# A change to a kernel

A Trainium2 kernel in Tile for eight cores. Each change is traced through the code before it is run; then its result is given, and at the end why.

## The inputs

From the reference program:

~~~python
kernel_name = 'mk_pixart_resid_d2_seqx_r8_2afe81'
~~~

The reference program's inputs, by name, type and shape, before any split over the cores:

~~~text
x: bfloat16 [2, 512, 128]
ctx_1024: bfloat16 [2, 77, 128]
condB_tau: bfloat16 [2]
fside_BxS2_0: bfloat16 [2, 77]
L0_xcond_Wq: bfloat16 [128, 128]
L0_xcond_bq: bfloat16 [128]
L0_xcond_Wk: bfloat16 [128, 128]
L0_xcond_bk: bfloat16 [128]
L0_xcond_Wv: bfloat16 [128, 128]
L0_xcond_bv: bfloat16 [128]
L0_xcond_Wo: bfloat16 [128, 128]
L0_xcond_bo: bfloat16 [128]
L0_ffn_gate_W: bfloat16 [8, 128]
L0_ffn_gate_b: bfloat16 [8]
L0_ffn_wi_W: bfloat16 [512, 128]
L0_ffn_wi_b: bfloat16 [512]
L0_ffn_wo_W: bfloat16 [128, 512]
L0_ffn_wo_b: bfloat16 [128]
L0_ffn_lora_A: bfloat16 [8, 4, 128]
L0_ffn_lora_B: bfloat16 [8, 512, 4]
L1_xcond_Wq: bfloat16 [128, 128]
L1_xcond_bq: bfloat16 [128]
L1_xcond_Wk: bfloat16 [128, 128]
L1_xcond_bk: bfloat16 [128]
L1_xcond_Wv: bfloat16 [128, 128]
L1_xcond_bv: bfloat16 [128]
L1_xcond_Wo: bfloat16 [128, 128]
L1_xcond_bo: bfloat16 [128]
L1_ffn_switch_w: bfloat16 [128, 8]
L1_ffn_switch_b: bfloat16 [8]
L1_ffn_w1: bfloat16 [8, 128, 512]
L1_ffn_b1: bfloat16 [8, 512]
L1_ffn_w2: bfloat16 [8, 512, 128]
L1_ffn_b2: bfloat16 [8, 128]
~~~

## The kernel

This version passes the check below.

~~~python
from contextlib import ExitStack
import ml_dtypes
import numpy as np
import concourse.bass as bass
from concourse import mybir
BF = mybir.dt.bfloat16
F32 = mybir.dt.float32
ACT = mybir.ActivationFunctionType
ALU = mybir.AluOpType
AX = mybir.AxisListType
H, SK, D, NE, F = 16, 77, 128, 8, 512
SP_ = 80
GROUPS = [(0, 320, 0, 4), (320, 480, 4, 6), (800, 480, 10, 6)]
CHUNKS = [(0, 1), (2, 3), (4, 5), (6, 7), (8, 9)]
GROUP_OF = [0, 1, 1, 2, 2]
C = 130
def input_shard_spec():
    return {
        "x": ("core_a", ("core_b", "hbm"), None),
        "ctx_1024": ("core_a", None, None),
        "condB_tau": ("core_a",),
        "fside_BxS2_0": ("core_a", None),
    }
def _constants():
    bf = ml_dtypes.bfloat16
    p = np.arange(128)
    col = np.arange(1280)
    head, key = col // SP_, col % SP_
    oh = ((p[:, None] - 1 == head[None, :]) & (key < SK)[None, :])
    bm = np.zeros((128, 10, 128), bool)
    for j in range(10):
        row = 128 * j + p
        bm[:, j, :] = (row[:, None] // SP_ == p[None, :] // 8) & (row % SP_ < SK)[:, None]
    c = np.zeros((128, C + 257), np.float32)
    c[:, 0:128] = np.eye(128) - 1.0 / 128
    c[:, 129] = 1.0 / 128
    c[:, C:C + 128] = oh[:, 256:384]
    c[:, C + 128:C + 256] = oh[:, 768:896]
    root = np.float32(np.sqrt(128e-5))
    c[0, C + 256] = np.float32(bf(root))
    c[1, C + 256] = root - c[0, C + 256]
    return oh.astype(bf), bm.reshape(128, 1280).astype(bf), c.astype(bf)
def kernel(tc, ins, outs):
    nc = tc.nc
    with ExitStack() as es:
        cp = es.enter_context(tc.sbuf_pool(name="const", bufs=1))
        pp = es.enter_context(tc.psum_pool(name="ps", bufs=1))
        with tc.manual_schedule():
            acc = body(tc, ins, cp, pp)
        every = cp.tile([64, 8, 2, D], BF, name="every")
        dst = outs[0][:, :, :].rearrange("b s d -> (b s) d").rearrange("(r h p b) d -> h p r (b d)", r=8, h=2, b=2)
        with tc.collective(replica_groups=[list(range(8))], shared_outs=[every[:]], sems=2) as cc:
            for h in range(2):
                cc.remote_dma_broadcast_einops(every[h * 32:(h + 1) * 32], acc[h * 64:(h + 1) * 64], remote_sem=cc.sems[h],
                                               repeat="R (p b) f -> S p R b f", sizes={"b": 2})
            for h in range(2):
                cc.wait_inc(cc.sems[h], 16, acquire=[every[h * 32:(h + 1) * 32]])
        for h in range(2):
            nc.sync.dma_start(out=dst[h], in_=every[h * 32:(h + 1) * 32].rearrange("p r b d -> p r (b d)"))
def body(tc, ins, cp, pp):
    nc = tc.nc
    V, A, P, T = nc.vector, nc.scalar, nc.gpsimd, nc.tensor
    def sb(shape, dt, n):
        return cp.tile(shape, dt, name=n)
    nb = [0]
    def bank(tag):
        nb[0] += 1
        return pp.tile([128, 512], F32, name=f"{tag}_{nb[0]}", tag=tag)
    def mm(o, l, r, start, stop):
        return T.matmul(o, l, r, start=start, stop=stop, skip_group_check=True)
    def dma(e, o, i):
        e.dma_start(out=o, in_=i)
    SPQ, ACQ, PQ = nc.sync, nc.scalar, nc.gpsimd
    oh_c, bm_c, c_c = (nc.inline_tensor(a, name=f"cst{i}") for i, a in enumerate(_constants()))
    W = {k: sb([128, D], BF, "n_" + k) for k in [f"L{i}_xcond_W{c}" for i in range(2) for c in "qkvo"]}
    x_b, ctx = sb([128, D], BF, "x_b"), sb([128, D], BF, "ctx")
    hm16, hmD, ohd = sb([128, H], BF, "hm16"), sb([128, 1280], BF, "hmD"), sb([128, 1280], BF, "ohd")
    bmD, cst = sb([128, 10, D], BF, "bmD"), sb([128, C + 257], BF, "cst")
    c0b, c1b = sb([128, 1], BF, "c0b"), sb([128, 6], BF, "c1b")
    rows = sb([128, 3, D], BF, "rows")
    ga, wi, wo = sb([128, D], BF, "ga"), sb([128, 4, D], BF, "wi"), sb([128, 128, 4], BF, "wo")
    bn, bn2 = sb([128, NE, 4, 4], BF, "bn"), sb([128, 4, NE, 4], BF, "bn2")
    bT = sb([128, 128, 4], BF, "bT")
    gbB, sbB = sb([128, 8], BF, "gbB"), sb([128, 8], BF, "sbB")
    b1 = sb([128, 128, 4], BF, "b1")
    b2z = sb([128, D], BF, "b2z")
    sw = sb([128, 8], BF, "sw")
    w1 = sb([128, NE, 128, 4], BF, "w1")
    w2 = sb([128, NE, 4, D], BF, "w2")
    ident = sb([128, 128], BF, "ident")
    ones_w = sb([128, 128], BF, "ones_w")
    zt = sb([128, 8, 128], BF, "zt")
    nm = [zt[:, g, :] for g in range(3)]
    msk, lt, gal, oh1, wd = (zt[:, g, :] for g in range(3, 8))
    cen = cst[:, 0:C]
    ctxT = sb([128, 3, SP_], BF, "ctxT")
    ks = [sb([128, SP_], BF, f"ks{i}") for i in range(2)]
    ones0 = ident[:, 0:1].broadcast_to([128, 128])
    wq1, xn2T = sb([128, D], BF, "wq1"), sb([128, D], BF, "xn2T")
    col = lambda k: ins[k][:].unsqueeze(1)
    row = lambda k: ins[k][:].unsqueeze(0)
    flat = lambda t: t.rearrange("p f c -> p (f c)")
    row3 = ohd[0:1, :].rearrange("p (h s) -> p h s", h=H)
    wz = sb([128, 128], BF, "wz")
    V.memset(wz[:], 0.0)
    V.memset(ones_w[:], 1.0)
    V.memset(ctx[64:128, :], 0.0)
    V.memset(rows[:], 0.0)
    V.memset(ohd[:], 0.0)
    V.memset(zt[:].rearrange("p a b -> p (a b)"), 0.0)
    V.memset(ctxT[:], 0.0)
    V.memset(ga[:], 0.0)
    eps = sb([128, 1], F32, "eps")
    V.memset(eps[:], 1e-5)
    for i in range(2):
        V.memset(ks[i][:, SK:], 0.0)
    for g in range(3):
        V.memset(nm[g][:, 0:1], 1.0)
    V.memset(msk[:, 32:33], 1.0)
    def spread(e, h0, hn):
        o = hmD[:, h0 * SP_:(h0 + hn) * SP_].rearrange("p (h s) -> p h s", s=SP_)
        i = hm16[:, h0:h0 + hn].unsqueeze(2).broadcast_to([128, hn, SP_])
        (e.copy if e is A else e.tensor_copy)(out=o, in_=i)
    A.preload_act_table_set("natural_log_exp_and_others")
    st, mv, rb0 = sb([128, 6], F32, "st"), sb([128, 2], F32, "mv"), sb([128, 1], BF, "rstd0")
    cen0 = sb([128, D], BF, "cen0")
    lnv = sb([128, 1], F32, "lnv0")
    dma(PQ, c0b[:], ins["condB_tau"][:].unsqueeze(0).broadcast_to([128, 1]))
    P.affine_select(out=ident[:], in_=ones_w[:], pattern=[[-1, 128]], compare_op=ALU.is_equal, fill=0.0, base=0, channel_multiplier=1)
    dma(SPQ, x_b[:], ins["x"][0])
    V.bn_stats(out=st[:], in_=x_b[:])
    V.bn_aggr(out=mv[:], in_=st[:])
    V.tensor_scalar(out=cen0[:], in0=ident[:], scalar1=1.0 / D, scalar2=None, op0=ALU.subtract)
    dma(PQ, row3[:, :, 0:SK], ins["fside_BxS2_0"][:, :].unsqueeze(1).broadcast_to([1, H, SK]))
    P.affine_select(out=hm16[:], in_=ones_w[:, 0:H], pattern=[[-8, H]], compare_op=ALU.is_ge, fill=0.0, base=0, channel_multiplier=1)
    P.affine_select(out=hm16[:], in_=hm16[:], pattern=[[8, H]], compare_op=ALU.is_ge, fill=0.0, base=7, channel_multiplier=-1)
    A.activation(out=lnv[:], in_=mv[:, 1:2], func=ACT.Ln, bias=eps[:], scale=1.0)
    A.activation(out=rb0[:], in_=lnv[:], func=ACT.Exp, scale=-0.5)
    spread(P, 0, 4)
    spread(P, 4, 6)
    dma(PQ, rows[0:1, 2, :], row("L1_xcond_bk"))
    dma(PQ, c1b[:, 0:1], col("L0_xcond_bo"))
    dma(PQ, c1b[:, 1:2], col("L0_xcond_bv"))
    P.memset(wd[0:1, 127:128], 1.0)
    P.memset(xn2T[:], 1.0)
    L = lambda k: dma(SPQ, W[k][:], ins[k][:, :])
    L("L0_xcond_Wk")
    dma(SPQ, ctx[0:SK, :], ins["ctx_1024"][0])
    L("L0_xcond_Wq")
    dma(SPQ, rows[0:1, 0, :], row("L0_xcond_bk"))
    dma(SPQ, rows[0:1, 1, :], row("L0_xcond_bq"))
    dma(SPQ, ohd[1:17, :], oh_c[1:17, :])
    L("L0_xcond_Wv")
    dma(SPQ, bmD[:].rearrange("p j d -> p (j d)"), bm_c[:, :])
    dma(SPQ, cst[:], c_c[:, :])
    L("L0_xcond_Wo")
    L("L1_xcond_Wk")
    dma(SPQ, wi[:], ins["L0_ffn_wi_W"][:, :].rearrange("(p c) d -> p c d", c=4))
    dma(SPQ, ga[0:32, :], ins["L0_ffn_lora_A"][:, :, :].rearrange("e r d -> (e r) d"))
    dma(SPQ, ga[32:40, :], ins["L0_ffn_gate_W"][:, :])
    L("L1_xcond_Wq")
    dma(SPQ, wq1[:, 127:128], col("L1_xcond_bq"))
    dma(SPQ, bn[:].rearrange("p e c r -> p e (c r)"), ins["L0_ffn_lora_B"][:, :, :].rearrange("e (p c) r -> p e (c r)", c=4))
    dma(SPQ, flat(wo[:]), ins["L0_ffn_wo_W"][:, :])
    dma(SPQ, gbB[:], ins["L0_ffn_gate_b"][:].unsqueeze(0).broadcast_to([128, 8]))
    P.memset(bT[:], 0.0)
    dma(SPQ, flat(bT[32:33]), ins["L0_ffn_wi_b"][:].unsqueeze(0))
    dma(SPQ, c1b[:, 2:3], col("L0_ffn_wo_b"))
    for k in ("Wv", "Wo"):
        L("L1_xcond_" + k)
    for i, k in enumerate(("L1_xcond_bv", "L1_xcond_bo")):
        dma(SPQ, c1b[:, 4 + i:5 + i], col(k))
    dma(SPQ, sw[:], ins["L1_ffn_switch_w"][:, :])
    dma(SPQ, sbB[:], ins["L1_ffn_switch_b"][:].unsqueeze(0).broadcast_to([128, 8]))
    def warm(b, n):
        for _ in range(n):
            mm(b[:, 0:128], wz[:], wz[:], True, True)
    def across(o, r, start=True):
        mm(o, r[:].broadcast_to([128, 128]), ident[:], start, True)
        return o
    class Attention:
        def __init__(self, i):
            self.i = i
            self.sc = [bank(f"sc{g}") for g in range(3)]
            self.pt = sb([128, 10, 128], BF, f"pt{i}")
            self.nmT = [sb([128, 128], BF, f"nmT{i}{g}") for g in range(3)]
        def bias(self, g):
            c0, cn, _, _ = GROUPS[g]
            mm(self.sc[g][:, 0:cn], ones0, ohd[:, c0:c0 + cn], True, False)
        def score(self, g, xT, km):
            c0, cn, _, _ = GROUPS[g]
            mm(self.sc[g][:, 0:cn], xT, km[:, c0:c0 + cn], self.i == 1, True)
        def top(self, g):
            c0, cn, h0, hn = GROUPS[g]
            V.tensor_reduce(out=nm[g][:, 1 + h0:1 + h0 + hn], in_=self.sc[g][:, 0:cn].rearrange("p (h s) -> p h s", s=SP_)[:, :, 0:SK],
                            axis=AX.X, op=ALU.max, negate=True)
        def st_begin(self):
            self.sct = {}
        def st_main(self, k, xT, km):
            self.sct[k] = bank(("st0", "st1", "sc1", "st2", "st0")[k])
            for n, j in enumerate(CHUNKS[k]):
                mm(self.sct[k][:, n * 128:(n + 1) * 128], km[:, j * 128:(j + 1) * 128], xT, n == 0, False)
        def nm_T(self, g, e):
            o = bank(f"sc{g}")[:, 0:128]
            mm(o, nm[g], ident[:], True, True)
            if e is A:
                A.copy(out=self.nmT[g][:], in_=o)
            else:
                V.tensor_copy(out=self.nmT[g][:], in_=o)
        def cross(self, k):
            g = GROUP_OF[k]
            mm(self.sct[k][:, 0:128], cst[:, C + (g - 1) * 128:C + g * 128], self.nmT[g - 1][:], False, False)
        def sub(self, k):
            for n, j in enumerate(CHUNKS[k]):
                mm(self.sct[k][:, n * 128:(n + 1) * 128], ohd[:, j * 128:(j + 1) * 128], self.nmT[GROUP_OF[k]][:], False, True)
        def exp(self, k):
            ch = CHUNKS[k]
            A.activation(out=self.pt[:, ch[0]:ch[-1] + 1, :].rearrange("p j t -> p (j t)"), in_=self.sct[k][:, 0:len(ch) * 128],
                         func=ACT.Exp, scale=float(8.0 ** -0.5))
        def sums(self, k):
            if k == 0:
                self.sm = bank("sc0")
            for j in CHUNKS[k]:
                mm(self.sm[:, 0:128], bmD[:, j, :], self.pt[:, j, :], j == 0, j == 9)
        def av(self, k):
            if k == 0:
                self.os = bank("sc2")
            for j in CHUNKS[k]:
                mm(self.os[:, 0:128], vbd[self.i][:, j, :], self.pt[:, j, :], j == 0, j == 9)
        def bias_out(self, S, ST, bo, bv):
            self.S, self.ST = S, ST
            bo, bv = bo.broadcast_to([128, 128]), bv.broadcast_to([128, 128])
            mm(S, bo, cen, False, False)
            mm(S, bv, woT[self.i][:], False, False)
            mm(ST, cen[:, 0:128], bo, False, False)
            mm(ST, woT[self.i][:, 0:128], bv, False, False)
        def finish(self):
            i = self.i
            ls, at = sb([128, 128], F32, f"ls{i}"), sb([128, 128], BF, f"at{i}")
            A.activation(out=self.sm[:, 128:256], in_=self.sm[:, 0:128], func=ACT.Ln)
            A.activation(out=ls[:], in_=self.sm[:, 128:256], func=ACT.Exp, scale=-1.0)
            V.tensor_tensor(out=at[:], in0=self.os[:, 0:128], in1=ls[:], op=ALU.mult)
            mm(self.S, at[:], woT[i][:], False, True)
            mm(self.ST, woT[i][:, 0:128], at[:], False, True)
    wkT = [sb([128, D], BF, f"wkT{i}") for i in range(2)]
    wvT = [sb([128, D], BF, f"wvT{i}") for i in range(2)]
    woT = [sb([128, C], BF, f"woT{i}") for i in range(2)]
    kbd = [sb([128, 1280], BF, f"kbd{i}") for i in range(2)]
    vun = [sb([128, 5, D], BF, f"vun{i}") for i in range(2)]
    vbd = [sb([128, 10, D], BF, f"vbd{i}") for i in range(2)]
    wqT, tau = sb([128, D], BF, "wqT"), sb([128, 1], F32, "tau")
    ctxTf = ctxT[:].rearrange("p r s -> p (r s)")
    def tr(o, src, w=128, start=True):
        mm(o[:, 0:w], src, ident[:] if w == 128 else cen, start, True)
        return o[:, 0:w]
    def key(i, b, evac=True):
        mm(b[:, 0:SK], wkT[i][:], ctxTf[:, 0:SK], i == 0, False)
        mm(b[:, 0:SK], rows[:, i * 2, :], ones_w[:, 0:SK], False, True)
        if evac:
            key_evac(i, b)
    def key_evac(i, b):
        V.tensor_scalar(out=ks[i][:, 0:SK], in0=b[:, 0:SK], scalar1=tau[:], scalar2=None, op0=ALU.mult)
    def key_bd(i, e, h0, hn):
        e.tensor_tensor(out=kbd[i][:, h0 * SP_:(h0 + hn) * SP_].rearrange("p (h s) -> p h s", s=SP_),
                        in0=ks[i][:].unsqueeze(1).broadcast_to([128, hn, SP_]),
                        in1=hmD[:, h0 * SP_:(h0 + hn) * SP_].rearrange("p (h s) -> p h s", s=SP_), op=ALU.mult)
    def value(i, o, j, start):
        off = (128 * j) % SP_
        mm(o, ctxTf[:, off:off + 128], wvT[i][:], start, True)
    def v_mask(i, e, j0, n):
        e.tensor_tensor(out=vbd[i][:, j0:j0 + n, :], in0=vun[i][:, j0 % 5:j0 % 5 + n, :], in1=bmD[:, j0:j0 + n, :], op=ALU.mult)
    xc0T, xn0T, xT, qT = sb([128, D], F32, "xc0T"), sb([128, D], BF, "xn0T"), sb([128, D], BF, "xT"), sb([128, D], BF, "qT")
    wb = bank("st2")
    warm(wb, 20)
    b_xT = tr(bank("x"), x_b[:])
    V.tensor_copy(out=xT[:], in_=b_xT)
    b_wk = tr(bank("sc0"), W["L0_xcond_Wk"][:])
    V.tensor_copy(out=wkT[0][:], in_=b_wk)
    warm(wb, 2)
    b_ctx = tr(bank("sc1"), ctx[:])
    b_xc = bank("x")[:, 0:128]
    mm(b_xc, cen0[:], xT[:], True, True)
    warm(wb, 1)
    b_r0 = across(bank("st1")[:, 0:128], rb0)
    A.copy(out=ctxT[:, 0, 0:SK], in_=b_ctx[:, 0:SK])
    A.copy(out=xc0T[:], in_=b_xc)
    b_wq = tr(bank("sc2"), W["L0_xcond_Wq"][:])
    V.tensor_copy(out=tau[:], in_=c0b[:])
    V.tensor_tensor(out=xn0T[:], in0=b_r0, in1=xc0T[:], op=ALU.mult)
    key(0, bank("st0"))
    A.copy(out=wqT[:], in_=b_wq)
    spread(A, 10, 6)
    warm(wb, 3)
    key_bd(0, V, 0, 4)
    b_q = bank("s")
    mm(b_q[:, 0:128], rows[:, 1, :], ones_w[:], True, False)
    mm(b_q[:, 0:128], wqT[:], xn0T[:], False, True)
    A.copy(out=qT[:], in_=b_q[:, 0:128])
    A.copy(out=ctxT[:, 1:3, 0:SK], in_=b_ctx[:, 0:SK].unsqueeze(1).broadcast_to([128, 2, SK]))
    warm(wb, 2)
    at0 = Attention(0)
    at0.bias(0)
    key_bd(0, V, 4, 6)
    key_bd(0, V, 10, 6)
    at0.score(0, qT[:], kbd[0])
    at0.top(0)
    at0.bias(1)
    at0.score(1, qT[:], kbd[0])
    at0.top(1)
    b_wv = tr(bank("x"), W["L0_xcond_Wv"][:])
    A.copy(out=wvT[0][:], in_=b_wv)
    at0.bias(2)
    at0.score(2, qT[:], kbd[0])
    at0.top(2)
    at0.nm_T(0, A)
    at0.st_begin()
    at0.st_main(0, qT[:], kbd[0])
    bv = bank("st2")
    for j in range(2):
        value(0, bv[:, j * 128:(j + 1) * 128], j, j == 0)
    A.copy(out=vun[0][:, 0:2, :].rearrange("p j d -> p (j d)"), in_=bv[:, 0:256])
    at0.st_main(1, qT[:], kbd[0])
    at0.nm_T(1, A)
    for j in range(2, 5):
        value(0, b_q[:, (j - 1) * 128:j * 128], j, False)
    V.tensor_copy(out=vun[0][:, 2:4, :].rearrange("p j d -> p (j d)"), in_=b_q[:, 128:384])
    at0.sub(0)
    at0.cross(1)
    at0.exp(0)
    b_w2 = bank("x")
    b_wk1 = tr(b_w2[:, 256:384], W["L1_xcond_Wk"][:])
    b_wo = tr(b_w2[:, 0:C], W["L0_xcond_Wo"][:], C, False)
    at0.nm_T(2, V)
    at0.sub(1)
    at0.exp(1)
    at0.st_main(2, qT[:], kbd[0])
    at0.sub(2)
    at0.exp(2)
    V.tensor_copy(out=vun[0][:, 4, :], in_=b_q[:, 384:512])
    v_mask(0, V, 0, 5)
    v_mask(0, P, 5, 3)
    v_mask(0, P, 8, 2)
    V.tensor_copy(out=wkT[1][:], in_=b_wk1)
    V.tensor_copy(out=woT[0][:], in_=b_wo)
    at0.st_main(3, qT[:], kbd[0])
    at0.cross(3)
    at0.st_main(4, qT[:], kbd[0])
    wiT, woc = sb([128, 4, 128], BF, "wiT"), sb([128, 4, C], BF, "woc")
    at0.sub(3)
    at0.exp(3)
    at0.sub(4)
    at0.exp(4)
    wq_r = W["L1_xcond_Wq"]
    V.tensor_tensor(out=wq1[:, 0:127], in0=wq_r[:, 0:127], in1=wq_r[:, 127:128].broadcast_to([128, 127]), op=ALU.subtract)
    at0.sums(0)
    at0.sums(1)
    at0.sums(2)
    S = bank("s")[:, 0:C]
    mm(S, xT[:], cen, True, False)
    mm(S[:, 128:129], ones_w[:], cst[:, C + 256:C + 257], False, False)
    bw = bank("sc1")
    def wi_T(c):
        mm(bw[:, c * 128:(c + 1) * 128], wi[:, c, :], ident[:], c == 0, c == 3)
    wi_T(0)
    wi_T(1)
    at0.sums(3)
    at0.av(0)
    at0.sums(4)
    P.tensor_copy(out=bn2[:], in_=bn[:].rearrange("p e c r -> p c e r"))
    for k in range(1, 5):
        at0.av(k)
    b_kg = bank("st1")
    mm(b_kg[:, 128:168], ga[:, :], ident[:, 0:40], True, True)
    key(1, b_kg, False)
    for c in (2, 3):
        wi_T(c)
    ST = bank("x")[:, 0:128]
    mm(ST, cen[:, 0:128], xT[:], True, False)
    at0.bias_out(S, ST, c1b[:, 0:1], c1b[:, 1:2])
    b_o = [bank("st2"), bank("sc1")]
    def wo_T(c):
        b_ = b_o[0] if c < 3 else b_o[1]
        mm(b_[:, (c % 3) * C:(c % 3 + 1) * C], wo[:, :, c], cen, c % 3 == 0, c >= 2)
    at0.finish()
    V.tensor_copy(out=gal[:, 0:40], in_=b_kg[:, 128:168])
    key_evac(1, b_kg)
    key_bd(1, P, 4, 6)
    key_bd(1, P, 10, 6)
    bb = bank("st0")
    for c in range(4):
        mm(bb[0:32, c * 128:(c + 1) * 128], bn2[:, c].rearrange("p e r -> p (e r)"), ident[:], c == 0, c == 3)
    A.copy(out=wiT[:].rearrange("p c d -> p (c d)"), in_=bw[:])
    def stats(n, *dts):
        sq, var, l = sb([128, 129], F32, "sq" + n), sb([128, 1], F32, "var" + n), sb([128, 1], F32, "lnv" + n)
        A.activation(out=sq[:], in_=S[:, 0:129], func=ACT.Square, scale=float(128.0 ** -0.5), accum_out=var[:])
        A.activation(out=l[:], in_=var[:], func=ACT.Ln)
        rs = [sb([128, 1], dt, f"rstd{n}{k}") for k, dt in enumerate(dts)]
        for r in rs:
            A.activation(out=r[:], in_=l[:], func=ACT.Exp, scale=-0.5)
        return rs
    xcT1, xnT1 = (sb([128, D], BF, n) for n in ("xcT1", "xnT1"))
    g1 = sb([128, 1280], BF, "g1")
    def g1_mm(g, b):
        c0, cn, _, _ = GROUPS[g]
        mm(b[:, 0:cn], wq1[:], kbd[1][:, c0:c0 + cn], True, False)
        mm(b[:, 0:cn], wd, ohd[:, c0:c0 + cn], False, True)
    def g1_evac(g, b, e):
        c0, cn, _, _ = GROUPS[g]
        (A.copy if e is A else e.tensor_copy)(out=g1[:, c0:c0 + cn], in_=b[:, 0:cn])
    rstd1, rb1 = stats("1", F32, BF)
    V.tensor_copy(out=xcT1[:], in_=ST)
    key_bd(1, V, 0, 4)
    bgl = bank("sc0")
    wo_T(0)
    mm(bgl[:, 0:40], xcT1[:], gal[:, 0:40], True, True)
    for c in range(1, 4):
        wo_T(c)
    b_r1 = across(b_o[1][:, 256:384], rb1, False)
    bga = bank("sc2")
    g1_mm(0, bga)
    low = sb([128, 32], F32, "low")
    lg0, mx0 = sb([128, 8], F32, "lg0"), sb([128, 1], F32, "mx0")
    V.scalar_tensor_tensor(out=lg0[:], in0=bgl[:, 32:40], scalar=rstd1[:], in1=gbB[:], op0=ALU.mult, op1=ALU.add)
    V.tensor_scalar(out=low[:], in0=bgl[:, 0:32], scalar1=rstd1[:], scalar2=None, op0=ALU.mult)
    V.tensor_reduce(out=mx0[:], in_=lg0[:], axis=AX.X, op=ALU.max)
    V.tensor_tensor(out=xnT1[:], in0=b_r1, in1=xcT1[:], op=ALU.mult)
    V.scalar_tensor_tensor(out=msk[:, 0:32].rearrange("p (e r) -> p e r", r=4), in0=lg0[:].unsqueeze(2).broadcast_to([128, 8, 4]),
                           scalar=mx0[:], in1=low[:].rearrange("p (e r) -> p e r", r=4), op0=ALU.is_ge, op1=ALU.mult)
    A.copy(out=bT[0:32].rearrange("p f c -> p c f"), in_=bb[0:32, :].rearrange("p (c f) -> p c f", c=4))
    A.copy(out=woc[:, 0:3, :].rearrange("p c d -> p (c d)"), in_=b_o[0][:, 0:3 * C])
    h0 = [bank("st1"), bank("st0")]
    hb = lambda c: h0[c // 2][:, c % 2 * 128:(c % 2 + 1) * 128]
    for c in (2, 3):
        mm(hb(c), wiT[:, c, :], xnT1[:], c % 2 == 0, False)
    b_m = tr(bank("sc0"), msk)
    for c in (0, 1):
        mm(hb(c), wiT[:, c, :], xnT1[:], c % 2 == 0, False)
    mm(S, c1b[:, 2:3].broadcast_to([128, 128]), cen, False, False)
    mm(ST, cen[:, 0:128], c1b[:, 2:3].broadcast_to([128, 128]), False, False)
    A.copy(out=lt[0:33, :], in_=b_m[0:33, :])
    A.copy(out=woc[:, 3, :], in_=b_o[1][:, 0:C])
    b_wv = tr(bank("st2"), W["L1_xcond_Wv"][:])
    V.tensor_copy(out=wvT[1][:], in_=b_wv)
    for c in (2, 3, 0, 1):
        mm(hb(c), bT[:, :, c], lt, False, c % 2 == 1)
    hT = sb([128, 4, 128], BF, "hT")
    for e, b_ in ((V, 1), (A, 0)):
        o, i_ = hT[:, 2 * b_:2 * b_ + 2, :].rearrange("p c t -> p (c t)"), h0[b_][:, 0:256]
        e.tensor_relu(out=o, in_=i_) if e is V else e.activation(out=o, in_=i_, func=ACT.Relu)
    bgb = bank("sc0")
    g1_mm(1, bgb)
    g1_evac(0, bga, V)
    g1_evac(1, bgb, V)
    for g in range(3):
        V.memset(nm[g][:, 0:1], 0.0)
    for c in (2, 3, 0, 1):
        mm(S, hT[:, c, :], woc[:, c, :], False, c == 1)
    for c in (3, 0, 1, 2):
        mm(ST, woc[:, c, 0:128], hT[:, c, :], False, c == 2)
    bgc = [bank("sc2"), bank("sc1")]
    for n in range(2):
        c0 = 800 + 240 * n
        mm(bgc[n][:, 0:240], wq1[:], kbd[1][:, c0:c0 + 240], True, False)
        mm(bgc[n][:, 0:240], wd, ohd[:, c0:c0 + 240], False, True)
    (rb2,) = stats("2", BF)
    bv, bv2 = bank("st2"), bank("st1")
    for j in range(4):
        value(1, bv[:, j * 128:(j + 1) * 128], j, j == 0)
    value(1, bv2[:, 256:384], 4, True)
    b_r2 = across(bank("st0")[:, 0:128], rb2)
    b_wo = tr(bv2, W["L1_xcond_Wo"][:], C, False)
    xcT2 = sb([128, D], F32, "xcT2")
    V.tensor_copy(out=xcT2[:], in_=ST)
    for n in range(2):
        V.tensor_copy(out=g1[:, 800 + 240 * n:1040 + 240 * n], in_=bgc[n][:, 0:240])
    V.tensor_tensor(out=xn2T[0:127, :], in0=b_r2[0:127], in1=xcT2[0:127, :], op=ALU.mult)
    A.copy(out=vun[1][:, 0:4, :].rearrange("p j d -> p (j d)"), in_=bv[:])
    A.copy(out=vun[1][:, 4, :], in_=bv2[:, 256:384])
    A.copy(out=woT[1][:], in_=b_wo)
    P.memset(b1[:], 0.0)
    P.memset(b2z[:], 0.0)
    dma(SPQ, flat(b1[0:8]), ins["L1_ffn_b1"][:, :])
    dma(SPQ, b2z[0:8, :], ins["L1_ffn_b2"][:, :])
    dma(SPQ, w1[:].rearrange("p e f c -> p e (f c)"), ins["L1_ffn_w1"][:, :, :].rearrange("e d f -> d e f"))
    dma(SPQ, w2[:].rearrange("p e c d -> p e (c d)"), ins["L1_ffn_w2"][:, :, :].rearrange("e (p c) d -> p e (c d)", c=4))
    at1 = Attention(1)
    for g in range(3):
        at1.score(g, xn2T[:], g1)
        at1.top(g)
    at1.st_begin()
    v_mask(1, P, 0, 3)
    v_mask(1, P, 3, 2)
    v_mask(1, P, 5, 2)
    at1.st_main(0, xn2T[:], g1)
    at1.nm_T(0, A)
    at1.st_main(1, xn2T[:], g1)
    at1.st_main(3, xn2T[:], g1)
    at1.nm_T(1, A)
    at1.sub(0)
    at1.cross(1)
    at1.exp(0)
    at1.nm_T(2, V)
    at1.sub(1)
    at1.exp(1)
    at1.st_main(2, xn2T[:], g1)
    at1.sub(2)
    at1.exp(2)
    v_mask(1, V, 7, 3)
    at1.cross(3)
    at1.sub(3)
    at1.exp(3)
    at1.st_main(4, xn2T[:], g1)
    at1.sub(4)
    at1.exp(4)
    for k in range(4):
        at1.sums(k)
    at1.av(0)
    at1.sums(4)
    for k in range(1, 5):
        at1.av(k)
    at1.bias_out(S, ST, c1b[:, 5:6], c1b[:, 4:5])
    wb = bank("st1")
    warm(wb, 4)
    at1.finish()
    xcT3 = sb([128, D], BF, "xcT3")
    (rstd3,) = stats("3", F32)
    V.tensor_copy(out=xcT3[:], in_=ST)
    warm(wb, 5)
    bl = bank("sc1")
    mm(bl[:, 0:8], xcT3[:], sw[:], True, True)
    warm(wb, 6)
    lg, mx, nx = sb([128, 8], F32, "lg"), sb([128, 1], F32, "mx"), sb([128, 1], F32, "nx")
    pe_, ps_, pr, ohf = sb([128, 8], F32, "pe_"), sb([128, 1], F32, "ps_"), sb([128, 1], F32, "pr"), sb([128, 8], F32, "ohf")
    V.scalar_tensor_tensor(out=lg[:], in0=bl[:, 0:8], scalar=rstd3[:], in1=sbB[:], op0=ALU.mult, op1=ALU.add)
    V.tensor_reduce(out=mx[:], in_=lg[:], axis=AX.X, op=ALU.max)
    V.scalar_tensor_tensor(out=oh1[:, 0:8], in0=lg[:], scalar=mx[:], in1=rstd3[:].broadcast_to([128, 8]), op0=ALU.is_ge, op1=ALU.mult)
    V.tensor_scalar(out=nx[:], in0=mx[:], scalar1=-1.0, scalar2=None, op0=ALU.mult)
    A.activation(out=pe_[:], in_=lg[:], func=ACT.Exp, bias=nx[:], accum_out=ps_[:])
    A.preload_act_table_set("gelu_apprx_tanh_and_others")
    P.tensor_scalar(out=ohf[:], in0=lg[:], scalar1=mx[:], scalar2=None, op0=ALU.is_ge)
    xm, mbu, omT = sb([128, NE, 128], BF, "xm"), sb([128, 6, 128], BF, "mbu"), sb([128, 128], BF, "omT")
    mb = [bank("sc0"), bank("sc2"), bank("st2"), bank("st0")]
    place = {0: (0, 0), 1: (1, 0), 2: (2, 0), 3: (2, 1), 4: (2, 2), 5: (2, 3), 6: (3, 0), 7: (3, 1)}
    def mask(e):
        n, k = place[e]
        mm(mb[n][:, k * 128:(k + 1) * 128], oh1[:, e:e + 1].broadcast_to([128, 128]), ident[:], k == 0, e in (0, 1, 5, 7))
    def masked(e, w):
        n, k = place[e]
        V.tensor_tensor(out=xm[:, e:e + w, :], in0=mb[n][:, k * 128:(k + w) * 128].rearrange("p (e t) -> p e t", e=w),
                        in1=xcT3[:].unsqueeze(1).broadcast_to([128, w, 128]), op=ALU.mult)
    mask(0)
    masked(0, 1)
    mask(1)
    masked(1, 1)
    for e in range(2, NE):
        mask(e)
    b_om = mb[3][:, 256:384]
    mm(b_om, oh1, ident[:], False, True)
    for e in (2, 4, 6):
        masked(e, 2)
    hh = [bank("st1"), bank("sc1")]
    h2 = sb([128, 4, 128], BF, "h2")
    hk = sb([128, 6, 4, 128], BF, "hk")
    half = lambda c: hh[c // 2][:, c % 2 * 128:(c % 2 + 1) * 128]
    def w1_mm(e, c):
        mm(half(c), w1[:, e, :, c], xm[:, e, :], e == 0 and c % 2 == 0, False)
    mean3, x3 = sb([128, 1], F32, "mean3"), sb([128, D], F32, "x3")
    V.tensor_copy(out=mean3[:], in_=S[:, 129:130])
    V.tensor_scalar(out=x3[:], in0=S[:, 0:128], scalar1=mean3[:], scalar2=None, op0=ALU.add)
    V.reciprocal(out=pr[:], in_=ps_[:])
    def unit(o, i):
        A.activation(out=o, in_=i, func=ACT.Sign)
    for e in range(4):
        for c in range(4):
            w1_mm(e, c)
    unit(omT[:], b_om)
    for n in range(2):
        unit(mbu[:, 2 * n:2 * n + 2, :].rearrange("p e t -> p (e t)"), mb[2][:, n * 256:(n + 1) * 256])
    V.tensor_scalar(out=mbu[:, 4:6, :].rearrange("p e t -> p (e t)"), in0=mb[3][:, 0:256], scalar1=0.0, scalar2=None, op0=ALU.is_gt)
    for q in range(2):
        for e in range(4, NE):
            for c in (2 * q, 2 * q + 1):
                w1_mm(e, c)
        for c in (2 * q, 2 * q + 1):
            mm(half(c), b1[:, :, c], omT[:], False, c % 2 == 1)
        A.activation(out=h2[:, 2 * q:2 * q + 2, :].rearrange("p c t -> p (c t)"), in_=hh[q][:, 0:256], func=ACT.Gelu_apprx_tanh)
        for n, w in ((0, 1), (1, 1), (2, 2), (4, 2)) if q == 0 else ((0, 2), (2, 2), (4, 2)):
            (P if (n, q) == (4, 0) else V).tensor_tensor(out=hk[:, n:n + w, 2 * q:2 * q + 2, :], in0=h2[:, 2 * q:2 * q + 2, :].unsqueeze(1).broadcast_to([128, w, 2, 128]),
                            in1=mbu[:, n:n + w, :].unsqueeze(2).broadcast_to([128, w, 2, 128]), op=ALU.mult)
    yA, Z = bank("sc2"), bank("sc0")
    mm(Z[:, 0:128], omT[:], b2z[:], True, False)
    tz = [sb([128, D], BF, f"tz{n}") for n in range(2)]
    def picked(es, q):
        for e in es:
            for c in (2 * q, 2 * q + 1):
                mm(Z[:, 0:128], hk[:, e, c, :], w2[:, 2 + e, c, :], False, False)
    def ys(q):
        for c in (2 * q, 2 * q + 1):
            mm(yA[:, 0:256], h2[:, c, :], w2[:, 0:2, c, :], c == 0, c == 3)
    ys(0)
    picked((0, 1), 0)
    ys(1)
    for n in range(2):
        A.activation(out=tz[n][:], in_=yA[:, n * 128:(n + 1) * 128], func=ACT.Copy, scale=ohf[:, n:n + 1])
    picked((2, 3), 0)
    picked((4, 5), 0)
    picked((0, 1), 1)
    picked((2, 3), 1)
    for n in range(2):
        mm(Z[:, 0:128], ident[:], tz[n][:], False, False)
    for e in (4, 5):
        for c in (2, 3):
            mm(Z[:, 0:128], hk[:, e, c, :], w2[:, 2 + e, c, :], False, (e, c) == (5, 3))
    acc = sb([128, D], BF, "acc")
    V.scalar_tensor_tensor(out=acc[:], in0=Z[:, 0:128], scalar=pr[:], in1=x3[:], op0=ALU.mult, op1=ALU.add)
    return acc
~~~

## The check

Each version is built for the chip and then run in the instruction-level simulator with its race detector on. The run must end, and the outputs must be finite and agree with the reference within bounds. A version can fail by a data race, a semaphore race, a deadlock, NaN or inf, wrong values, a read of memory that it has not written, or a refusal by the build. The simulator fills memory that was never written with NaN and refuses most reads of bytes that still belong to an earlier tile. Tile gives a tile its slot at its first write; tiles of one tag take their slots in the order in which the code first writes them, while other ready work may be reordered; a deadlock over slots is found when the kernel is built. The race detector takes semaphore waits and drains, with what follows from them, as order. Queue order serves between TensorE's matmuls and transposes, except in the row-tile case below; on another engine it does not order a compute instruction's write after an earlier compute instruction's read, whatever the distance. It also counts as data races, when nothing orders them, two engines on one PSUM bank and 32-partition quadrant, reads included; two matmuls from different row tiles of one tiling mode into one bank and quadrant; and two Pool instructions in which different Q7 cores both read or both write the same 16 partitions, the cores being counted from each operand's start partition. A wait on an engine's compute instruction covers its earlier compute instructions. Most reads of SBUF or PSUM bytes last written under another tensor's name are refused, padding included.

## Change 1, to the kernel above

~~~diff
--- before.py
+++ after.py
@@ -80,7 +80,7 @@
     rows = sb([128, 3, D], BF, "rows")
     ga, wi, wo = sb([128, D], BF, "ga"), sb([128, 4, D], BF, "wi"), sb([128, 128, 4], BF, "wo")
     bn, bn2 = sb([128, NE, 4, 4], BF, "bn"), sb([128, 4, NE, 4], BF, "bn2")
-    bT = sb([128, 128, 4], BF, "bT")
+    bT, wib = sb([128, 128, 4], BF, "bT"), sb([128, 128, 4], BF, "wib")
     gbB, sbB = sb([128, 8], BF, "gbB"), sb([128, 8], BF, "sbB")
     b1 = sb([128, 128, 4], BF, "b1")
     b2z = sb([128, D], BF, "b2z")
@@ -89,9 +89,10 @@
     w2 = sb([128, NE, 4, D], BF, "w2")
     ident = sb([128, 128], BF, "ident")
     ones_w = sb([128, 128], BF, "ones_w")
-    zt = sb([128, 8, 128], BF, "zt")
+    zt = sb([128, 5, 128], BF, "zt")
     nm = [zt[:, g, :] for g in range(3)]
-    msk, lt, gal, oh1, wd = (zt[:, g, :] for g in range(3, 8))
+    oh1, wd = zt[:, 3, :], zt[:, 4, :]
+    gal, blk = sb([128, 40], BF, "gal"), sb([128, 4, 32], BF, "blk")
     cen = cst[:, 0:C]
     ctxT = sb([128, 3, SP_], BF, "ctxT")
     ks = [sb([128, SP_], BF, f"ks{i}") for i in range(2)]
@@ -116,7 +117,6 @@
         V.memset(ks[i][:, SK:], 0.0)
     for g in range(3):
         V.memset(nm[g][:, 0:1], 1.0)
-    V.memset(msk[:, 32:33], 1.0)
     def spread(e, h0, hn):
         o = hmD[:, h0 * SP_:(h0 + hn) * SP_].rearrange("p (h s) -> p h s", s=SP_)
         i = hm16[:, h0:h0 + hn].unsqueeze(2).broadcast_to([128, hn, SP_])
@@ -163,8 +163,11 @@
     dma(SPQ, bn[:].rearrange("p e c r -> p e (c r)"), ins["L0_ffn_lora_B"][:, :, :].rearrange("e (p c) r -> p e (c r)", c=4))
     dma(SPQ, flat(wo[:]), ins["L0_ffn_wo_W"][:, :])
     dma(SPQ, gbB[:], ins["L0_ffn_gate_b"][:].unsqueeze(0).broadcast_to([128, 8]))
-    P.memset(bT[:], 0.0)
-    dma(SPQ, flat(bT[32:33]), ins["L0_ffn_wi_b"][:].unsqueeze(0))
+    P.memset(wib[:], 0.0)
+    P.memset(blk[:], 0.0)
+    for g in range(4):
+        P.memset(blk[32 * g:32 * g + 32, g, :], 1.0)
+    dma(SPQ, flat(wib[0:1]), ins["L0_ffn_wi_b"][:].unsqueeze(0))
     dma(SPQ, c1b[:, 2:3], col("L0_ffn_wo_b"))
     for k in ("Wv", "Wo"):
         L("L1_xcond_" + k)
@@ -388,7 +391,7 @@
     key_bd(1, P, 10, 6)
     bb = bank("st0")
     for c in range(4):
-        mm(bb[0:32, c * 128:(c + 1) * 128], bn2[:, c].rearrange("p e r -> p (e r)"), ident[:], c == 0, c == 3)
+        mm(bb[:, c * 128:(c + 1) * 128], bn2[:, c].rearrange("p e r -> p (e r)").unsqueeze(1).broadcast_to([128, 4, 32]), ident[:], c == 0, c == 3)
     A.copy(out=wiT[:].rearrange("p c d -> p (c d)"), in_=bw[:])
     def stats(n, *dts):
         sq, var, l = sb([128, 129], F32, "sq" + n), sb([128, 1], F32, "var" + n), sb([128, 1], F32, "lnv" + n)
@@ -418,31 +421,32 @@
     b_r1 = across(b_o[1][:, 256:384], rb1, False)
     bga = bank("sc2")
     g1_mm(0, bga)
-    low = sb([128, 32], F32, "low")
+    low, msk, lt = (sb([128, 4, 32], BF, n) for n in ("low", "msk", "lt"))
     lg0, mx0 = sb([128, 8], F32, "lg0"), sb([128, 1], F32, "mx0")
     V.scalar_tensor_tensor(out=lg0[:], in0=bgl[:, 32:40], scalar=rstd1[:], in1=gbB[:], op0=ALU.mult, op1=ALU.add)
-    V.tensor_scalar(out=low[:], in0=bgl[:, 0:32], scalar1=rstd1[:], scalar2=None, op0=ALU.mult)
+    V.scalar_tensor_tensor(out=low[:], in0=bgl[:, 0:32].unsqueeze(1).broadcast_to([128, 4, 32]), scalar=rstd1[:], in1=blk[:],
+                           op0=ALU.mult, op1=ALU.mult)
     V.tensor_reduce(out=mx0[:], in_=lg0[:], axis=AX.X, op=ALU.max)
     V.tensor_tensor(out=xnT1[:], in0=b_r1, in1=xcT1[:], op=ALU.mult)
-    V.scalar_tensor_tensor(out=msk[:, 0:32].rearrange("p (e r) -> p e r", r=4), in0=lg0[:].unsqueeze(2).broadcast_to([128, 8, 4]),
-                           scalar=mx0[:], in1=low[:].rearrange("p (e r) -> p e r", r=4), op0=ALU.is_ge, op1=ALU.mult)
-    A.copy(out=bT[0:32].rearrange("p f c -> p c f"), in_=bb[0:32, :].rearrange("p (c f) -> p c f", c=4))
+    er = lambda t: t[:].rearrange("p k (e r) -> p k e r", r=4)
+    V.scalar_tensor_tensor(out=er(msk), in0=lg0[:].unsqueeze(1).unsqueeze(3).broadcast_to([128, 4, 8, 4]),
+                           scalar=mx0[:], in1=er(low), op0=ALU.is_ge, op1=ALU.mult)
+    V.transpose(out=lt[:].rearrange("p k e -> p (k e)"), in_=msk[:].rearrange("p k e -> p (k e)"))
+    A.copy(out=bT[:].rearrange("p f c -> p c f"), in_=bb[:].rearrange("p (c f) -> p c f", c=4))
     A.copy(out=woc[:, 0:3, :].rearrange("p c d -> p (c d)"), in_=b_o[0][:, 0:3 * C])
     h0 = [bank("st1"), bank("st0")]
     hb = lambda c: h0[c // 2][:, c % 2 * 128:(c % 2 + 1) * 128]
-    for c in (2, 3):
-        mm(hb(c), wiT[:, c, :], xnT1[:], c % 2 == 0, False)
-    b_m = tr(bank("sc0"), msk)
-    for c in (0, 1):
-        mm(hb(c), wiT[:, c, :], xnT1[:], c % 2 == 0, False)
+    for c in range(4):
+        mm(hb(c), wib[:, :, c], ones_w[:], c % 2 == 0, False)
+    for c in (2, 3, 0, 1):
+        mm(hb(c), wiT[:, c, :], xnT1[:], False, False)
     mm(S, c1b[:, 2:3].broadcast_to([128, 128]), cen, False, False)
     mm(ST, cen[:, 0:128], c1b[:, 2:3].broadcast_to([128, 128]), False, False)
-    A.copy(out=lt[0:33, :], in_=b_m[0:33, :])
     A.copy(out=woc[:, 3, :], in_=b_o[1][:, 0:C])
     b_wv = tr(bank("st2"), W["L1_xcond_Wv"][:])
     V.tensor_copy(out=wvT[1][:], in_=b_wv)
     for c in (2, 3, 0, 1):
-        mm(hb(c), bT[:, :, c], lt, False, c % 2 == 1)
+        mm(hb(c), bT[:, :, c], lt[:].rearrange("p k e -> p (k e)"), False, c % 2 == 1)
     hT = sb([128, 4, 128], BF, "hT")
     for e, b_ in ((V, 1), (A, 0)):
         o, i_ = hT[:, 2 * b_:2 * b_ + 2, :].rearrange("p c t -> p (c t)"), h0[b_][:, 0:256]
~~~

### Trace

1. Hunks in order.
 - Tiles: `wib` is added ([128,128,4], 1024 B). `zt` shrinks from 8 to 5 slices. `oh1, wd` become slices 3 and 4. `gal` ([128,40]) and `blk` ([128,4,32]) become own tiles.
 - `V.memset(msk[:, 32:33], 1.0)` is dropped.
 - The Pool memset of `bT` becomes memsets of `wib`, of `blk`, and four memsets of `blk[32 * g:32 * g + 32, g, :]`. The bias DMA goes to `wib[0:1]`.
 - `bb` (tag st0) is filled on 128 partitions from a stationary broadcast [128,4,32].
 - `low, msk, lt` become BF [128,4,32]. A Vector transpose replaces the PE transpose, so a bank of tag sc0 and its ScalarE copy go.
 - `h0` is opened by bias matmuls over four chunks. The last matmuls take `lt` flattened.

2. Arithmetic of the mask. `low[t,k,er]` is `bgl[t,er]*rstd1[t]*blk[t,k,er]`, and `blk` is 1 only where t//32 == k. Token 37 keeps k=1 and is 0 at k=0,2,3. The gate compare multiplies by 0 or 1. Rounding to bf16 happens once, in `low`; before, it happened once in `msk`. The values agree.

3. Does the block transpose give the right layout? The Trainium skill's VectorE page says the DVE transposes a 4×4 grid of independent 32×32 blocks. Block (a,k) becomes `lt[32a+i, 32k+j] = msk[32a+j, k, i]`, nonzero only for a=k. Token 37 thus sits in column 37, partitions 32 to 63. Only diagonal blocks carry data, so a full transpose would give the same tile. Input and output are both bf16 in SBUF.

4. `bT` must hold B on each partition group. The stationary broadcast has 4·32 = 128 columns, so `bb[32a+er, c*128+f]` repeats for a=0..3. The copy `bT[:]` from `bb[:]` writes all 128 partitions, all 512 elements. The contraction for token 37 picks group 1 only: the sum over er, once. `er`, `msk`, `lt` are written before their reads.

5. Bias: `wib` is zero apart from partition 0, and `ones_w` is all 1. Output (f,t) is wi_b[4f+c], the old layout. The DMA overlaps the `wib` memset, a tile dependency that Tile tracks.

6. PSUM flags and tags. c=0 starts st1, c=1 goes to its other columns with cleared bits, c=2 starts st0, c=3 likewise. All later matmuls use start False and accumulate; stop falls at c odd, the last into each bank. The st0 slot needs `bb` read, which `A.copy(out=bT...)` does, earlier in the code. Tag sc0 goes from `bgl` to `bgb`, with `lg0` and `low` the readers of `bgl`. No slot cycle appears.

7. Operands of the new Vector instructions. `low` has one PSUM input (`bgl`) and one SBUF input. The `msk` instruction has three free dims, with in0 steps 0,1,0; the `hk` product already carries three free dims on `tensor_tensor`. All start at partition 0, so no quadrant mismatch arises. Whether the builder takes a two-dim free pattern as stationary is not shown; the width is 128 either way.

8. `zt` readers: `oh1` columns beyond 8 and `wd` outside [0,127] stay zero through `V.memset(zt...)`. `gal[:, 0:40]` is written fully before `mm(bgl[:, 0:40], ...)`. Growth is about 1.3 KB, and no tile is large.

9. Pool memsets of `blk`. The trips are g=0 partitions 0–31, g=1 32–63, g=2 64–95, g=3 96–127. Every earlier Pool compute operand starts at partition 0, so core k always had 16k..16k+15. Counted from the start partition, the g=3 memset puts core 0 on 96–111 and core 1 on 112–127. The full `P.memset(blk[:], 0.0)` puts cores 6 and 7 there. The Trainium skill's GPSIMD page states that consecutive Pool instructions are not a barrier between Q7 cores; a wait on completion is needed.

10. Do waits order them? The full memset and the partial ones overlap in bytes on one tile, so Tile has a write-after-write dependency and may emit a wait; that wait is not printed. The partial ones touch disjoint partitions among themselves.

11. What about the next Pool instruction on other bytes? After g=3 comes `v_mask(0, P, 5, 3)`, which writes `vbd` on 128 partitions; cores 6 and 7 write 96–127. It shares no tile with `blk`. Its inputs `vun` and `bmD` come from Vector and ScalarE copies and an SP DMA. The `wib` DMA waits on the `wib` memset, which precedes the `blk` ones, and so covers none of them. The first reader of `blk` is the `low` instruction on Vector, much later. No dependency in the printed code orders g=1..3 before `v_mask`. The check counts two Pool instructions whose different cores both write the same 16 partitions, with no condition on bytes in its wording. That meets the pair: core 0 on 96–111 in the memset, core 6 in `v_mask`.

12. Does Tile add a wait for that hazard itself? It derives waits from tile access; a core-level wait between unrelated tiles is not shown. This is the open point.

13. Weighing: values, space, flags and slots all close. The remaining exposure is the four memsets at starts 0, 32, 64 and 96, the first off-zero Pool operands in the kernel. With no printed dependency ordering g=1..3 ahead of `v_mask(0, P, 5, 3)`, the likeliest failure is a data race on Pool. A pass would rest on a wait emitted for Q7 cores that the printed code does not show.

Verdict before the run: it fails with a data race (chance of passing: 42 in 100).

### Result

The version was refused by the build.

~~~text
AssertionError: matmul: the stationary operand (lhsT) lowers to [[128, 128], [0, 4], [1, 32]], which must be a [K, M] pattern with exactly one free dimension (got 3 dims including the partition dim); slice or rearrange lhsT so its free dims merge (the compiler back end: "RHS AP can only have one free dimension")
~~~

## Trying a fix

The message refuses the `bb` matmul's stationary operand, the point that step 7 left open. `bn2[:, c]` flattens to 32 contiguous columns, and `unsqueeze(1).broadcast_to([128, 4, 32])`, the line the change brought in, puts a repeat in front: 128 partitions at step 128, then [0, 4] and [1, 32]. A step of 0 cannot merge with the 32-column run, so two free dimensions remain where one is allowed. The repair chosen is to supply 128 stationary columns at one uniform step, with each group of 32 holding all of (e, r). Storing the four copies in `bn2` does that and keeps the four full-width matmuls. The other new broadcasts feed Vector instructions, and the flattened `lt` is contiguous, so no other matmul operand has this slip.

~~~diff
--- before.py
+++ after.py
@@ -80,5 +80,5 @@
     rows = sb([128, 3, D], BF, "rows")
     ga, wi, wo = sb([128, D], BF, "ga"), sb([128, 4, D], BF, "wi"), sb([128, 128, 4], BF, "wo")
-    bn, bn2 = sb([128, NE, 4, 4], BF, "bn"), sb([128, 4, NE, 4], BF, "bn2")
+    bn, bn2 = sb([128, NE, 4, 4], BF, "bn"), sb([128, 4, 4, NE, 4], BF, "bn2")
     bT, wib = sb([128, 128, 4], BF, "bT"), sb([128, 128, 4], BF, "wib")
     gbB, sbB = sb([128, 8], BF, "gbB"), sb([128, 8], BF, "sbB")
@@ -370,5 +370,6 @@
     at0.av(0)
     at0.sums(4)
-    P.tensor_copy(out=bn2[:], in_=bn[:].rearrange("p e c r -> p c e r"))
+    for k in range(4):
+        P.tensor_copy(out=bn2[:, :, k], in_=bn[:].rearrange("p e c r -> p c e r"))
     for k in range(1, 5):
         at0.av(k)
@@ -392,5 +393,5 @@
     bb = bank("st0")
     for c in range(4):
-        mm(bb[:, c * 128:(c + 1) * 128], bn2[:, c].rearrange("p e r -> p (e r)").unsqueeze(1).broadcast_to([128, 4, 32]), ident[:], c == 0, c == 3)
+        mm(bb[:, c * 128:(c + 1) * 128], bn2[:, c].rearrange("p k e r -> p (k e r)"), ident[:], c == 0, c == 3)
     A.copy(out=wiT[:].rearrange("p c d -> p (c d)"), in_=bw[:])
     def stats(n, *dts):
~~~

Each `bn2[:, c]` is now 128 contiguous columns, so the operand has one free dimension. The tile grows by 768 bytes per partition, and each copy keeps three free dimensions. Two faults may have been hidden: the `msk` instruction carries three free dimensions on `scalar_tensor_tensor`, which has no printed precedent, and the offset Pool memsets of `blk` may race as steps 9 to 12 describe. These weigh more than the patch itself. Chance of passing: 42 in 100.

The patched version was refused by the build.

~~~text
AssertionError: scalar_tensor_tensor: in0 lowers to [[8, 128], [0, 4], [1, 8], [0, 4]], which has 3 free dimensions of more than one element; the compiler back end takes at most two besides the partition dimension (contiguous dimensions merge: slice or rearrange the operand so that they do, or issue one scalar_tensor_tensor per outer index) (the compiler back end: "ScalarTensorTensor instruction requires 2D or 3D inputs")
~~~

### A second try, on top of the first

The first fault is gone: the build passes `bb` and stops at one that it hid. In the `msk` product, in0 is `lg0` with two broadcasts: 128 partitions at step 8, then [0, 4] for k, [1, 8] for e and [0, 4] for r. Steps 0, 1, 0 cannot merge, so three free dimensions remain where two are allowed. The change added k in front; the `hk` precedent of step 7 is a `tensor_tensor`. One instruction per k leaves (e, r), the form used before the change. The `low` product has [0, 4] and [1, 32], within the limit. Steps 9 to 12 name another exposure: memsets of `blk` at starts 32, 64 and 96 put Q7 cores 0 and 1 on partitions of other cores, next to unrelated Pool writes. Vector memsets keep the same data without Q7 cores.

~~~diff
--- before.py
+++ after.py
@@ -165,7 +165,7 @@
     dma(SPQ, gbB[:], ins["L0_ffn_gate_b"][:].unsqueeze(0).broadcast_to([128, 8]))
     P.memset(wib[:], 0.0)
-    P.memset(blk[:], 0.0)
+    V.memset(blk[:], 0.0)
     for g in range(4):
-        P.memset(blk[32 * g:32 * g + 32, g, :], 1.0)
+        V.memset(blk[32 * g:32 * g + 32, g, :], 1.0)
     dma(SPQ, flat(wib[0:1]), ins["L0_ffn_wi_b"][:].unsqueeze(0))
     dma(SPQ, c1b[:, 2:3], col("L0_ffn_wo_b"))
@@ -431,6 +431,7 @@
     V.tensor_tensor(out=xnT1[:], in0=b_r1, in1=xcT1[:], op=ALU.mult)
     er = lambda t: t[:].rearrange("p k (e r) -> p k e r", r=4)
-    V.scalar_tensor_tensor(out=er(msk), in0=lg0[:].unsqueeze(1).unsqueeze(3).broadcast_to([128, 4, 8, 4]),
-                           scalar=mx0[:], in1=er(low), op0=ALU.is_ge, op1=ALU.mult)
+    for k in range(4):
+        V.scalar_tensor_tensor(out=er(msk)[:, k], in0=lg0[:].unsqueeze(2).broadcast_to([128, 8, 4]),
+                               scalar=mx0[:], in1=er(low)[:, k], op0=ALU.is_ge, op1=ALU.mult)
     V.transpose(out=lt[:].rearrange("p k e -> p (k e)"), in_=msk[:].rearrange("p k e -> p (k e)"))
     A.copy(out=bT[:].rearrange("p f c -> p c f"), in_=bb[:].rearrange("p (c f) -> p c f", c=4))
~~~

Each `msk` instruction now has the two free dimensions of the original, and the four together write all 128 columns before the transpose reads them. With `blk` on Vector, every Pool compute operand again starts at partition 0. The `blk` memsets need only their own order, which Tile tracks. What remains untested is the Vector transpose of the whole tile and any fault of order later in the build. Chance of passing: 80 in 100.

The patched version passed the check.

The pass confirms that the replicated `bn2` and the four `msk` products build and give right values; the patched version was not run on a chip. Both refusals are cured and the change is kept. Moving the `blk` memsets to Vector went in together with the `msk` cure, so the printed runs prove neither its need nor a race before it. The forecast's "need only their own order" is false: the `low` product, which reads `blk`, must follow them too.

## Why change 1 failed

Two build rules decide the case, and both come from the messages. A matmul's stationary operand must be a [K, M] pattern with exactly one free dimension. A `scalar_tensor_tensor` input may have at most two free dimensions of more than one element after merging.

The kernel before the change kept both. Its `bn2[:, c]` merged to one contiguous run, and its gate product had only (e, r) on `lg0`. The change put a replica dimension of step 0 in front of each. For `bn2` a merge with [1, 32] would need an outer step of 32; for `lg0` one with [1, 8] would need an outer step of 8.

The two cures differ. The stationary columns are replicated in memory, and the same M = 128 product is formed. The gate product is issued once per k, four times over two free dimensions. The build met the matmul first, so the second fault showed only when the first was gone.

On a chip. The build refuses this version, so no program exists and nothing reaches a chip.

The trace in hindsight. Step 7 reached both spots and left them. It wrote "Whether the builder takes a two-dim free pattern as stationary is not shown; the width is 128 either way", and the open question was absent from the weighing in step 13. For the `msk` instruction it listed the steps 0, 1, 0 but took comfort from the `hk` product, a `tensor_tensor`, whose limit need not be that of a `scalar_tensor_tensor`. Each printed `scalar_tensor_tensor` before the change has at most two free dimensions. Likewise, stationary operands of the original such as `wo[:, :, c]` (one strided dimension) and `bn2[:, c].rearrange("p e r -> p (e r)")` have one.

Steps 9 to 13 forecast a Pool race between the `blk` memsets and `v_mask(0, P, 5, 3)`. The first two versions were refused before a simulation, and the patched version has those memsets on Vector, so the runs neither bear the forecast out nor refute it. Step 4 followed the stationary columns correctly but checked values only.

Step 8's growth recounts to 1232 B before padding, not about 1.3 KB; the larger `bn2` of the patched version adds 768 B.

To carry over. When a change broadcasts or reshapes an operand, write out its step and count pairs, merge what merges, and compare the free dimensions with that instruction's own limit: one for a matmul's stationary operand, two of more than one element for `scalar_tensor_tensor`. A step-0 replica in front of a contiguous run does not merge, and a precedent on another instruction does not settle the limit.
